# A change to a kernel

A Trainium2 kernel in raw Bass. Each change is traced through the code before it is run; then its result is given, and at the end why.

## The inputs

From the reference program:

~~~python
kernel_name = 'mk_lm_tower_d1_tok_ids2048_r4_aa84c8'
~~~

The reference program's inputs, by name, type and shape:

~~~text
x: int32 [8, 1024]
L0_tok_frequencies: float32 [50257, 64]
L0_tok_phases: float32 [50257, 64]
L0_tok_amplitudes: float32 [50257, 64]
L0_tok_W_proj: float32 [512, 128]
L0_tok_b_proj: float32 [512]
L0_tok_token_bias: float32 [50257, 512]
L0_attn_q_w: float32 [512, 512]
L0_attn_q_b: float32 [512]
L0_attn_k_w: float32 [512, 512]
L0_attn_k_b: float32 [512]
L0_attn_v_w: float32 [512, 512]
L0_attn_v_b: float32 [512]
L0_attn_o_w: float32 [512, 512]
L0_attn_o_b: float32 [512]
L0_ffn_gate_w: float32 [32, 512]
L0_ffn_bias: float32 [32]
L0_ffn_w_gate: float32 [32, 256, 512]
L0_ffn_w_up: float32 [32, 256, 512]
L0_ffn_w_down: float32 [32, 512, 256]
L0_ffn_sg: float32 [256, 512]
L0_ffn_su: float32 [256, 512]
L0_ffn_sd: float32 [512, 256]
~~~

## The kernel

This version passes the check below. Parts that the changes do not touch are left out, as marked.

~~~python
from contextlib import ExitStack
import concourse.bass as bass
from concourse import mybir
F32 = mybir.dt.float32
BF16 = mybir.dt.bfloat16
I32 = mybir.dt.int32
U32 = mybir.dt.uint32
ALU = mybir.AluOpType
ACT = mybir.ActivationFunctionType
AXX = mybir.AxisListType.X
EXP_LN_TABLES = "natural_log_exp_and_others"
P = 128
NB, T = 8, 1024
D = 512
DC = D // P
NF = 64
H, HD = 16, 32
G = H * HD // P
HG = H // G
NT = T // P
E, TOPK, INNER, CAP = 32, 6, 256, 192
MC = INNER // P
HALF = T // 2
# ... lines 24 to 27 left out
NROW = NF * 3 + D
XROW = D + 1 + E
TOKENS = NB * T
SLOT_T = CAP // 2
NEG = -1e30
def wait_from_1(eng, sem, value):
    if isinstance(value, int) and value <= 0:
        return
    eng.wait_ge(sem, value)
# ... lines 37 to 41 left out
        self.eng, self.sem, self.before, self.n = eng, sem, before, 0
    def done(self, instruction):
        instruction.then_inc(self.sem, 1)
        self.n += 1
# ... lines 46 to 55 left out
def embed(nc, io, dram):
    with ExitStack() as ctx:
        def sb(name, shape, dt=F32):
            return ctx.enter_context(nc.sbuf_tensor("e_" + name, shape, dt))
        def sem(name):
            return ctx.enter_context(nc.semaphore("e_" + name))
        w_proj = sb("w_proj", [P, D])
# ... lines 63 to 68 stand in the diff
        empty_slots = sb("empty_slots", [SLOT_T, 2, XROW])
        spare = sb("spare", [SLOT_T, 2])
        index_all = sb("index_all", [P, NB * NT], I32)
        index = sb("index", [P, 2, NT], I32)
        rows = [sb(f"rows{p}", [P, NT, NROW]) for p in range(2)]
        theta = sb("theta", [P, NT, NF])
# ... lines 75 to 79 left out
        waves_t = sb("waves_t", [P, NT, P])
        hidden = [sb(f"hidden{p}", [P, NT, D]) for p in range(2)]
        stats = sb("stats", [P, NT, 6])
        moments = sb("moments", [P, NT, 2])
# ... lines 84 to 86 left out
        ps_wave = [ctx.enter_context(nc.psum_tensor(f"e_ps_wave{p}", [P, 512], F32)) for p in range(2)]
        ps_hid = [ctx.enter_context(nc.psum_tensor(f"e_ps_hid{p}", [P, 512], F32)) for p in range(2)]
        ps_tr = [ctx.enter_context(nc.psum_tensor(f"e_ps_tr{p}", [P, 512], F32)) for p in range(2)]
        consts_in = sem("consts_in")
        slots_set = sem("slots_set")
        slots_out = sem("slots_out")
# ... lines 93 to 99 stand in the diff
        wave_ps_full = sem("wave_ps_full")
        waves_t_done = sem("waves_t_done")
# ... lines 102 to 118 left out
        def _(sp):
# ... lines 120 to 127 left out
            with sp.Fori(0, NB // 2) as pair:
# ... lines 129 to 132 left out
                for p in range(2):
                    b = pair * 2 + p
                    sp.wait_ge(residual_done, NT * (b + 1))
                    sp.dma_start(dram["hidden"][b].rearrange("(t p) d -> p t d", p=P),
                                 hidden[p][:]).then_inc(hidden_out[p], 16)
                    sp.wait_ge(normed_t_done, NT * (b + 1) + TWO)
                    sp.dma_start(dram["normed_t"][b], normed_t[p][:]).then_inc(normed_out[p], 16)
            sp.dma_start(io["out"][TOKENS:TOKENS + CAP, :].rearrange("(j p) x -> p j x", p=SLOT_T),
                         empty_slots[:, :, 0:D]).then_inc(slots_out, 16)
            sp.wait_ge(slots_out, 16 * (E + 1))
            for p in range(2):
                sp.wait_ge(hidden_out[p], 16 * (NB // 2) + 16)
                sp.wait_ge(normed_out[p], 16 * (NB // 2) + 16)
        @block.gpsimd
# ... lines 147 to 152 stand in the diff
            nc.gpsimd.tensor_copy(empty_slots[:, :, D], spare[:]).then_inc(slots_set, 1)
            with pool.Fori(0, NB // 2) as pair:
                for p in range(2):
                    b = pair * 2 + p
                    pool.wait_ge(rows_free[p], pair + 1)
                    nc.gpsimd.tensor_copy(index[:, p, :], index_all[:, bass.ds(b * NT, NT)]).then_inc(index_done, 1)
                    wait_apart(pool, index_done, b + 1, passed)
                    for t in range(NT):
# ... lines 161 to 172 stand in the diff
                        pool.wait_ge(normed_done, NT * b + t + 1)
                        nc.gpsimd.tensor_tensor(hidden[p][:, t, :], hidden[p][:, t, :], b_out[:],
                                                ALU.add).then_inc(residual_done, 1)
        @block.vector
        def _(dve):
            for p in range(2):
                dve.sem_inc(rows_free[p], 1)
            dve.sem_inc(hidden_done, TWO)
            dve.wait_ge(consts_in, 16 * N_CONSTS)
            with dve.Fori(0, NB // 2) as pair:
                for p in range(2):
# ... lines 184 to 203 left out
                    nc.vector.scalar_tensor_tensor(angle_abs[:], angle[:], -1.0, angle[:], ALU.mult, ALU.max).then_inc(angles_done, 1)
                    dve.wait_ge(sines_done, 2 * b + 2)
                    dve.wait_ge(wave_ps_full, 2 * b + TWO)
# ... lines 207 to 213 stand in the diff
                        nc.vector.tensor_tensor(hidden[p][:, t, :], ps_hid[t % 2][:], rows[p][:, t, 3 * NF:NROW],
                                                ALU.add).then_inc(hidden_done, 1)
                        dve.wait_ge(hidden_done, NT * b + t + 1 + TWO)
                        chain.done(nc.vector.bn_stats(stats[:, t, :], hidden[p][:, t, :]))
                        chain.wait_apart(passed)
                        chain.done(nc.vector.bn_aggr(moments[:, t, :], stats[:, t, :]))
                    chain.wait()
                    nc.vector.tensor_copy(deviation[:], moments[:, :, 1]).then_inc(variance_done, 1)
                    dve.sem_inc(rows_free[p], 1)
# ... lines 223 to 231 left out
        def _(act):
            act.sem_inc(waves_t_done, 1)
            act.sem_inc(normed_t_done, TWO)
            with act.Fori(0, NB // 2) as pair:
                for p in range(2):
# ... lines 237 to 250 left out
                    for t in range(NT):
                        act.wait_ge(tr_ps_full, NT * b + t + 5)
                        nc.scalar.activation(normed_t[p][:, :, t * P:(t + 1) * P],
                                             ps_tr[t % 2][:].rearrange("p (c m) -> p c m", c=DC),
                                             ACT.Identity).then_inc(normed_t_done, 1)
        @block.tensor
        def _(pe):
            pe.sem_inc(tr_ps_full, 4)
# ... lines 259 to 264 stand in the diff
                    pe.wait_ge(waves_done, b + 1)
                    pe.wait_ge(waves_t_done, 2 * b + 1)
                    for t in range(NT):
                        mm = nc.tensor.transpose(ps_wave[t // 4][:, (t % 4) * P:(t % 4 + 1) * P], waves[:, t, :], ident[:])
                        if t % 4 == 3:
                            mm.then_inc(wave_ps_full, 1)
# ... lines 271 to 277 stand in the diff
                        pe.wait_ge(normed_t_done, NT * b + t + 1)
                        for c in range(DC):
                            mm = nc.tensor.transpose(ps_tr[t % 2][:, c * P:(c + 1) * P],
                                                     normed[:, t % 4, c * P:(c + 1) * P], ident[:])
                        mm.then_inc(tr_ps_full, 1)
ITEMS = [(half, j, h) for half in range(2) for j in range(NT * (half + 1) // 2) for h in range(HG)]
N_ITEMS = len(ITEMS)
HALF_ITEMS = HG * NT // 2
LAG = 3
# ... lines 287 to 292 stand in the diff
N_ROW_USES = len(ROWS) + 2
PROJECTIONS = [("q", 0), ("k", 0), ("q", 1), ("k", 1), ("v", 0), ("v", 1)]
N_PROJ = len(PROJECTIONS)
QUARTERS = 4
Q_SLOTS = 11
def plan(step_projects, tail):
# ... lines 299 to 311 left out
    if step_projects:
        first = 2 if tail else 0
# ... lines 314 to 322 left out
def attend(nc, io, dram):
    with ExitStack() as ctx:
        def sb(name, shape, dt=F32):
            return ctx.enter_context(nc.sbuf_tensor("a_" + name, shape, dt))
        def ps(name):
            return ctx.enter_context(nc.psum_tensor("a_" + name, [P, 512], F32))
        def sem(name):
            return ctx.enter_context(nc.semaphore("a_" + name))
# ... lines 331 to 337 left out
        ident, ident_b = sb("ident", [P, P]), sb("ident_b", [P, P], BF16)
# ... lines 339 to 342 left out
        token = sb("token", [P, 2])
# ... lines 344 to 350 left out
        attn_t = sb("attn_t", [P, G, T])
        exact = [sb(f"exact{p}", [P, HALF]) for p in range(2)]
        rest = sb("rest", [P, HALF])
        hi, mid, lo = ([sb(f"{n}{p}", [P, HALF], BF16) for p in range(2)] for n in ("hi", "mid", "lo"))
        row_max = sb("row_max", [P, NT, HG, 2])
        max_cols = sb("max_cols", [P, NT, P], BF16)
        max_rows = sb("max_rows", [P, T], BF16)
# ... lines 358 to 364 stand in the diff
        rstd, variance, square = sb("rstd", [P, 2]), sb("variance", [P, 2]), sb("square", [P, 2])
        gate_e = sb("gate_e", [P, 2 * P])
        inner_t = sb("inner_t", [P, MC, 2 * P])
        minus_abs, plus, soft_e, soft_w, soft_ln, soft, score, ranked, chosen = (
# ... lines 369 to 375 stand in the diff
        chosen_b, counts_b = sb("chosen_b", [P, 2, E], BF16), sb("counts_b", [P, 2, E], BF16)
        counts = sb("counts", [P, E])
        ps_rows = [ps(f"ps_rows{k}") for k in range(2)]
        ps_scores = [ps(f"ps_scores{k}") for k in range(2)]
        ps_attn, ps_sum = ps("ps_attn"), ps("ps_sum")
        ps_dense = [ps(f"ps_dense{k}") for k in range(2)]
        consts_in, consts_made = sem("consts_in"), sem("consts_made")
        normed_in = sem("normed_in")
        dense_full = [sem(f"dense_full{k}") for k in range(2)]
        dense_free = [sem(f"dense_free{k}") for k in range(2)]
        hi_done, rest_done, mid_done, lo_done = (sem(n) for n in ("hi_done", "rest_done", "mid_done", "lo_done"))
        q_parts_out, k_parts_out, stacks_in = sem("q_parts_out"), sem("k_parts_out"), sem("stacks_in")
        rows_full, rows_done, max_done, max_rows_in = (
# ... lines 389 to 395 stand in the diff
        var_done, rstd_log, rstd_guessed, normed_done = (
# ... lines 397 to 400 left out
        counted, placed, scattered, rows_free = (sem(n) for n in ("counted", "placed", "scattered", "rows_free"))
# ... lines 402 to 414 left out
        def dense_before(s, tails, n):
            return N_PROJ // 2 * (s + 1) + PER_QUARTER * QUARTERS // 2 * tails + n // 2
        def shape(n):
            half, j, h = ITEMS[n]
# ... lines 419 to 428 left out
        def number_of(uses, kind, arg):
            return next(n for slot in uses for k, a, n in slot if (k, a) == (kind, arg))
        block = ctx.enter_context(nc.Block())
        @block.sync
        def _(sp):
# ... lines 434 to 443 left out
            def write_parts(s, p, k):
                cols = slice(k // 2 * HALF, (k // 2 + 1) * HALF)
# ... lines 446 to 451 left out
            def read_stacks(s, p, k):
                cols = slice(k // 2 * HALF, (k // 2 + 1) * HALF)
# ... lines 454 to 492 left out
            def step(s, g, p, b=None, last=False, tail_b=None):
                uses = plan(not last, tail_b is not None)
                if tail_b is not None:
                    for j in range(2):
                        load_hidden(tail_b, 0, j)
                if not last:
                    stacks(s + 1, 1 - p)
                if g == 2 and b is not None:
                    sp.wait_ge(dense_full[1], dense_before(s, b, 0) + N_PROJ // 2)
                    load_normed(b + 1)
                if tail_b is not None:
                    for q in range(QUARTERS - 1):
                        tail(s, tail_b, q, uses)
                if not last:
                    move_maxima(s + 1, 1 - p)
                if tail_b is not None:
                    tail(s, tail_b, QUARTERS - 1, uses)
# ... lines 510 to 519 left out
            for j in range(2):
                load_hidden(NB - 1, 0, j)
            for q in range(QUARTERS):
                tail(FINAL - 1, NB - 1, q, plan(False, True))
            for j in range(2):
                sp.wait_ge(out_stored[j], FREE + 16 * QUARTERS * NB)
            sp.wait_ge(scattered, SCATTERS * QUARTERS * NB)
# ... lines 527 to 533 stand in the diff
            nc.gpsimd.memset(row_max[:], NEG)
            nc.gpsimd.memset(counts[:], 0.0).then_inc(consts_made, 1)
# ... lines 536 to 542 left out
            def scatter(b, q):
                wait_apart(pool, placed, QUARTERS * b + q + 1, passed)
# ... lines 545 to 552 stand in the diff
                uses = plan(not last, tail_b is not None)
                for n in range(N_ITEMS):
                    for kind, arg, _ in uses[n]:
# ... lines 556 to 562 stand in the diff
            with pool.Fori(0, NB - 1) as b:
                for g in (1, 2, 3):
                    step(b * G + g)
                step(b * G + G, tail_b=b)
            for g in (1, 2, 3):
# ... lines 568 to 573 stand in the diff
            act.wait_ge(consts_in, 16 * N_CONSTS)
            nc.scalar.mul(q_b[:], q_b[:], SCALE).then_inc(consts_made, 1)
            act.wait_ge(consts_made, N_MADE)
            def take_projection(s, g, k, bank, before):
                wait_from_1(act, rest_done, 4 * s + k - 1)
                act.wait_ge(dense_full[bank], before + 1)
                bias, scale = (q_b, SCALE) if k % 2 == 0 else (k_b, 1.0)
                nc.scalar.activation(exact[k % 2][:], ps_dense[bank][:], ACT.Identity, bias=bias[:, g:g + 1],
                                     scale=scale).then_inc(dense_free[bank], 1)
            def soften(s, n):
                width = shape(n)[4]
                wait_from_1(act, attn_added, N_ITEMS * s + n - N_PROBS + 1)
# ... lines 586 to 591 stand in the diff
                act.wait_ge(rstd_log, x + 1)
                nc.scalar.activation(rstd[:], rstd[:], ACT.Exp, scale=-0.5).then_inc(rstd_guessed, 1)
            def take_turned(j, bank, before):
                act.wait_ge(dense_full[bank], before + 1)
                nc.scalar.activation(rows_t[:, :, j * P:(j + 1) * P],
                                     ps_dense[bank][:].rearrange("p (c m) -> p c m", c=DC),
                                     ACT.Identity).then_inc(dense_free[bank], 1)
            def soften_gate(x, m, bank, before):
                wait_from_1(act, inner_done, MC * x + m)
                act.wait_ge(dense_full[bank], before + 1)
                nc.scalar.activation(gate_e[:], ps_dense[bank][:, 0:2 * P], ACT.Exp, scale=-1.0).then_inc(gate_e_done, 1)
# ... lines 603 to 612 left out
            def dense(s, g, tails, slot, tail_b):
                for kind, arg, n in slot:
# ... lines 615 to 624 left out
                    elif kind == "turn":
                        take_turned(j, bank, before)
                    elif kind == "route":
                        soft_plus(x)
                    elif kind == "up":
# ... lines 630 to 649 stand in the diff
        def _(dve):
            dve.wait_ge(consts_in, 16 * N_CONSTS)
            nc.vector.tensor_copy(ident_b[:], ident[:])
            nc.vector.tensor_copy(before_b[:], before_f)
            nc.vector.tensor_scalar(mask_b[:], before_f, NEG, None, ALU.mult)
# ... lines 655 to 683 left out
            def maxima(s):
                dve.wait_ge(rows_done, N_ROW_USES * s + len(ROWS))
                cols = max_cols[:].rearrange("p i (h d) -> p i h d", d=HD)[:, :, :, 0]
                nc.vector.tensor_tensor(cols, row_max[:, :, :, 0], row_max[:, :, :, 1], ALU.max).then_inc(max_done, 1)
                wait_from_1(dve, max_rows_in, 16 * HG * s)
# ... lines 689 to 702 stand in the diff
                nc.vector.tensor_tensor(hidden[j][:], ps_dense[bank][:], hidden[j][:], ALU.add).then_inc(dense_free[bank], 1)
                dve.wait_ge(dense_free[bank], before + 1)
                chain.done(nc.vector.bn_stats(stats[:, j, :], hidden[j][:]))
                chain.wait_apart(passed)
                chain.done(nc.vector.bn_aggr(moments[:, j, :], stats[:, j, :]))
# ... lines 708 to 714 stand in the diff
                chain.done(nc.vector.tensor_tensor(square[:], square[:], variance[:], ALU.mult))
                chain.wait()
                chain.done(nc.vector.tensor_scalar(square[:], square[:], -0.5, 1.5, ALU.mult, ALU.add))
                chain.wait()
                chain.done(nc.vector.tensor_tensor(rstd[:], rstd[:], square[:], ALU.mult))
# ... lines 720 to 726 stand in the diff
                dve.wait_ge(dense_full[bank], before + 1)
                chain.done(nc.vector.tensor_scalar(plus[:], logits, 0.0, None, ALU.max))
# ... lines 729 to 747 left out
            def choose(x, chain):
# ... lines 749 to 775 left out
                for j in range(2):
                    chain.done(nc.vector.tensor_copy(counts_b[:, j, :], counts[:]))
                    chain.wait()
                    instruction = nc.vector.tensor_tensor(counts[:], counts[:], chosen[:, j, :], ALU.add)
                    if j == 0:
                        chain.done(instruction)
# ... lines 782 to 788 stand in the diff
                                        ALU.mult).then_inc(dense_free[bank], 1)
                chain.done(nc.vector.tensor_tensor(chosen[:], chosen[:], score[:], ALU.mult))
                chain.wait()
                chain.done(nc.vector.tensor_reduce(total[:], chosen[:], AXX, ALU.add))
                dve.wait_ge(dense_free[bank], before + 1)
                chain.done(nc.vector.tensor_reduce(place[:], at_top[:], AXX, ALU.add))
                chain.wait()
                chain.done(nc.vector.reciprocal(total_inv[:], total[:]))
                chain.done(nc.vector.tensor_scalar(over[:], place[:], float(CAP), float(E * CAP), ALU.is_ge, ALU.mult))
                chain.done(nc.vector.scalar_tensor_tensor(place[:], top_f[:, :, 0:TOPK], float(CAP), place[:],
# ... lines 799 to 807 stand in the diff
                nc.vector.tensor_copy(place_i[:], place[:]).then_inc(placed, 1)
            def gate(x, m, bank, before, chain):
                g, u = ps_dense[bank][:, 0:2 * P], ps_dense[bank][:, 2 * P:4 * P]
                dve.wait_ge(gate_e_done, MC * x + m + 1)
                chain.done(nc.vector.tensor_scalar(gate_e[:], gate_e[:], 1.0, None, ALU.add))
                chain.wait()
                chain.done(nc.vector.reciprocal(gate_e[:], gate_e[:]))
                chain.wait()
                chain.done(nc.vector.tensor_tensor(gate_e[:], g, gate_e[:], ALU.mult))
                chain.wait()
                nc.vector.tensor_tensor(gate_e[:], u, gate_e[:], ALU.mult).then_inc(dense_free[bank], 1)
# ... lines 819 to 823 left out
            def dense(s, g, p, tails, slot, tail_b, chains):
                for kind, arg, n in slot:
# ... lines 826 to 845 left out
                        if j == 1:
                            choose(x, chain)
# ... lines 848 to 859 stand in the diff
                for n in range(N_ITEMS):
# ... lines 861 to 875 stand in the diff
                        maxima(s + 1)
            for k, (kind, half) in enumerate(PROJECTIONS):
                if kind == "v":
                    take_values(0, 0, 0, half, k % 2, k // 2)
# ... lines 880 to 884 left out
            step(0, 0, 0, 0, first=True)
            with dve.Fori(0, NB - 1) as b:
                for g in (1, 2, 3):
                    step(b * G + g, g, g % 2, b)
# ... lines 889 to 895 stand in the diff
                dense(FINAL - 1, 0, 0, NB - 1, slot, NB - 1, chains)
        @block.tensor
        def _(pe):
            pe.wait_ge(consts_in, 16 * N_CONSTS)
            pe.wait_ge(consts_made, N_MADE)
            def project(s, g, kind, half, bank, before):
                wait_from_1(pe, dense_free[bank], before)
                w = {"q": q_w, "k": k_w, "v": v_w}[kind]
                if kind == "v":
                    for t in range(NT // 2):
                        tile = half * NT // 2 + t
                        for c in range(DC):
                            mm = nc.tensor.matmul(ps_dense[bank][:, t * P:(t + 1) * P], normed_t[:, c, tile * P:(tile + 1) * P],
                                                  w[:, c, g * P:(g + 1) * P], start=(c == 0), stop=(c == DC - 1))
                else:
                    for c in range(DC):
                        mm = nc.tensor.matmul(ps_dense[bank][:], w[:, c, g * P:(g + 1) * P],
# ... lines 913 to 922 left out
            def turn_maxima(s):
                pe.wait_ge(max_done, s + 1)
                for k in range(2):
                    pe.wait_ge(rows_done, N_ROW_USES * s + len(ROWS) + k - 1)
                    for i in range(NT // 2):
                        mm = nc.tensor.matmul(ps_rows[k][:, i * P:(i + 1) * P], max_cols[:, k * NT // 2 + i, :],
                                              ident_b[:], start=True, stop=True)
                    mm.then_inc(rows_full, 1)
            def scores(s, p, n):
                half, j, h, i0, width = shape(n)
                if n == 0:
                    pe.wait_ge(max_rows_in, 16 * HG * (s + 1))
                wait_from_1(pe, exp_done, N_ITEMS * s + n - 1)
# ... lines 936 to 941 left out
            def attend_item(s, p, n, tails):
                half, j, h, i0, width = shape(n)
                if n == 0:
# ... lines 945 to 951 stand in the diff
                last_j = (half + 1) * NT // 2 - 1
                nc.tensor.matmul(ps_attn[heads, at], values[p][:, j, heads], probs[n % N_PROBS][:, 0:width],
                                 start=(j == 0), stop=(j == last_j))
                nc.tensor.matmul(ps_sum[heads, at], ones[:], probs[n % N_PROBS][:, 0:width],
                                 start=(j == 0), stop=(j == last_j)).then_inc(attn_added, 1)
            def out_project(b, q, j, bank, before):
                wait_from_1(pe, dense_free[bank], before)
                pe.wait_ge(heads_done, 2 * G * b + 2 * G - (1 if q < QUARTERS // 2 else 0))
                tile = 2 * q + j
                for g in range(G):
# ... lines 962 to 972 stand in the diff
                for j in range(2):
                    for c in range(DC):
                        mm = nc.tensor.matmul(ps_dense[bank][:, j * E:(j + 1) * E], rows_t[:, c, j * P:(j + 1) * P],
                                              router_w[:, c, :], start=(c == 0), stop=(c == DC - 1))
                mm.then_inc(dense_full[bank], 1)
            def up(m, bank, before):
                wait_from_1(pe, dense_free[bank], before)
                for k, w in enumerate((sg, su)):
                    for c in range(DC):
                        mm = nc.tensor.matmul(ps_dense[bank][:, k * 2 * P:(k + 1) * 2 * P], w[:, c, m * P:(m + 1) * P],
                                              rows_t[:, c, :], start=(c == 0), stop=(c == DC - 1))
                mm.then_inc(dense_full[bank], 1)
            def down(x, j, bank, before):
                wait_from_1(pe, dense_free[bank], before)
                pe.wait_ge(inner_done, MC * (x + 1))
                for m in range(MC):
                    mm = nc.tensor.matmul(ps_dense[bank][:], inner_t[:, m, j * P:(j + 1) * P], sd[:, m, :],
                                          start=(m == 0), stop=(m == MC - 1))
                mm.then_inc(dense_full[bank], 1)
            def count_earlier(x, bank, before):
# ... lines 993 to 996 left out
                nc.tensor.matmul(ps_dense[bank][:, 0:2 * E], ones_b[:], counts_b[:].rearrange("p j e -> p (j e)"),
                                 start=False, stop=True).then_inc(dense_full[bank], 1)
            def dense(s, g, tails, uses, slot, tail_b):
                for kind, arg, n in slot:
# ... lines 1001 to 1005 left out
                    x = tail_b * QUARTERS + q
# ... lines 1007 to 1013 stand in the diff
                            pe.wait_ge(dense_free[n_turn % 2], dense_before(s, tails, n_turn) + 1)
# ... lines 1015 to 1017 left out
                    elif kind == "down":
# ... lines 1019 to 1021 left out
            def step(s, g, p, tails, first=False, last=False, tail_b=None, b_next=None):
                uses = plan(not last, tail_b is not None)
                for n in range(N_ITEMS):
                    scores(s, p, n)
                    if not last:
                        for k in row_items(n):
                            row_scores(s + 1, 1 - p, k)
                    if n >= LAG:
                        attend_item(s, p, n - LAG, tails)
                    elif not first:
                        attend_item(s - 1, 1 - p, N_ITEMS + n - LAG, tails)
                    if b_next is not None and n == 0:
                        pe.wait_ge(normed_in, 16 * (b_next + 1))
                    dense(s, (g + 1) % G, tails, uses, uses[n], tail_b)
                    if n == MAX_SLOT and not last:
                        turn_maxima(s + 1)
# ... lines 1038 to 1052 left out
            uses = plan(False, True)
            for slot in uses:
                dense(FINAL - 1, 0, NB - 1, uses, slot, NB - 1)
def experts(nc, io, dram):
    with ExitStack() as ctx:
        def sb(name, shape, dt=F32):
            return ctx.enter_context(nc.sbuf_tensor("x_" + name, shape, dt))
        def sem(name):
            return ctx.enter_context(nc.semaphore("x_" + name))
        ident = sb("ident", [P, P])
        w_gate, w_up = ([sb(f"{n}{p}", [P, DC, INNER]) for p in range(2)] for n in ("w_gate", "w_up"))
        w_down = [sb(f"w_down{p}", [P, MC, D]) for p in range(2)]
        rows = [sb(f"rows{p}", [SLOT_T, 2, XROW]) for p in range(2)]
# ... lines 1066 to 1071 left out
        ps_turn, ps_up, ps_y = ([ctx.enter_context(nc.psum_tensor(f"x_{n}{k}", [P, 512], F32)) for k in range(2)]
                                for n in ("ps_turn", "ps_up", "ps_y"))
        ident_in = sem("ident_in")
        rows_in, up_in, down_in = ([sem(f"{n}{p}") for p in range(2)] for n in ("rows_in", "up_in", "down_in"))
        turn_full, rows_t_done, up_full, gate_e_done = (
            sem(n) for n in ("turn_full", "rows_t_done", "up_full", "gate_e_done"))
        gate_step, inner_done, marks_done, down_full, y_done, added = (
# ... lines 1079 to 1107 left out
        def _(pe):
            def turn(e, pair, p):
                pe.wait_ge(rows_in[p], 16 * (pair + 1))
                for j in range(2):
                    wait_from_1(pe, rows_t_done, 2 * (e - 1) + j + 1)
                    for c in range(DC):
                        mm = nc.tensor.transpose(ps_turn[j][:, c * SLOT_T:(c + 1) * SLOT_T],
                                                 rows[p][:, j, c * P:(c + 1) * P], ident[0:SLOT_T, 0:SLOT_T])
                    mm.then_inc(turn_full, 1)
            def expert(pair, p, last=False):
# ... lines 1118 to 1120 left out
                for m in range(MC):
                    wait_from_1(pe, inner_done, MC * (e - 1) + m + 1)
                    for k, w in enumerate((w_gate[p], w_up[p])):
                        for c in range(DC):
# ... lines 1125 to 1132 stand in the diff
                    wait_from_1(pe, y_done, 2 * (e - 1) + j + 1)
                    for m in range(MC):
                        mm = nc.tensor.matmul(ps_y[j][0:SLOT_T, :], inner_t[p][:, m, j * SLOT_T:(j + 1) * SLOT_T],
                                              w_down[p][:, m, :], start=(m == 0), stop=(m == MC - 1))
                    mm.then_inc(down_full, 1)
# ... lines 1138 to 1143 stand in the diff
            def take_turned(e, p):
                for j in range(2):
                    act.wait_ge(turn_full, 2 * e + j + 1)
                    nc.scalar.activation(rows_t[p][:, :, j * SLOT_T:(j + 1) * SLOT_T],
                                         ps_turn[j][:, 0:DC * SLOT_T].rearrange("p (c m) -> p c m", c=DC),
                                         ACT.Identity).then_inc(rows_t_done, 1)
# ... lines 1150 to 1159 left out
        def _(dve):
# ... lines 1161 to 1165 left out
            def expert(pair, p, last=False):
                e = pair * 2 + p
                chain = Chain(dve, gate_step, 3 * MC * e)
                for m in range(MC):
                    g, u = ps_up[m][:, 0:CAP], ps_up[m][:, CAP:2 * CAP]
                    dve.wait_ge(gate_e_done, MC * e + m + 1)
                    chain.done(nc.vector.tensor_scalar(gate_e[m][:], gate_e[m][:], 1.0, None, ALU.add))
                    chain.wait()
                    chain.done(nc.vector.reciprocal(gate_e[m][:], gate_e[m][:]))
                    chain.wait()
# ... lines 1176 to 1190 stand in the diff
                e = pair * 2 + p
                for j in range(2):
                    wait_apart(pool, y_done, 2 * e + j + 1, passed)
                    wait_apart(pool, added, 16 * (2 * e + j), passed)
                    nc.gpsimd.indirect_dma_start(
                        io["out"], bass.IndirectOffsetOnAxis(ap=index[p][:, j:j + 1], axis=0), y[p][:, j, :],
                        None, compute_op=ALU.add).then_inc(added, 16)
            for_experts(pool, add)
            pool.wait_ge(added, 32 * E)
def build(nc, io):
    dram = {
        "hidden": nc.dram_tensor("d_hidden", (NB, T, D), F32, kind="Internal").ap(),
        "normed_t": nc.dram_tensor("d_normed_t", (NB, P, DC, T), F32, kind="Internal").ap(),
        "slots": nc.dram_tensor("d_slots", (E, CAP, XROW), F32, kind="Internal").ap(),
        "q_parts": nc.dram_tensor("d_q_parts", (2, HG, 3, HD, T), BF16, kind="Internal").ap(),
        "k_parts": nc.dram_tensor("d_k_parts", (2, HG, 4, HD, T), BF16, kind="Internal").ap(),
# ... lines 1207 to 1210 left out
def layout(inputs):
    import numpy as np
    a = {k: np.asarray(v) for k, v in inputs.items()}
    def rows(v):
# ... lines 1215 to 1262 left out
~~~

## The check

Each version is built for the chip and then run in the instruction-level simulator with its race detector on. The run must end, and the outputs must be finite and agree with the reference within bounds. A version can fail by a data race, a semaphore race, a deadlock, NaN or inf, wrong values, a read of memory that it has not written, or a refusal by the build. The simulator fills memory that was never written with NaN and refuses most reads of bytes that still belong to an earlier tile. The race detector takes semaphore waits and drains, with what follows from them, as order. Queue order serves between TensorE's matmuls and transposes, except in the row-tile case below; on another engine it does not order a compute instruction's write after an earlier compute instruction's read, whatever the distance. It also counts as data races, when nothing orders them, two engines on one PSUM bank and 32-partition quadrant, reads included; two matmuls from different row tiles of one tiling mode into one bank and quadrant; and two Pool instructions in which different Q7 cores both read or both write the same 16 partitions, the cores being counted from each operand's start partition. A wait on an engine's compute instruction covers its earlier compute instructions. Most reads of SBUF or PSUM bytes last written under another tensor's name are refused, padding included.

## Change 1, to the kernel above

~~~diff
--- before.py
+++ after.py
@@ -63,6 +63,7 @@
         ident = sb("ident", [P, P])
         b_proj = sb("b_proj", [P, D])
         b_out = sb("b_out", [P, D])
+        one_row = sb("one_row", [1, P])
         position = sb("position", [P, NT])
         half_pi = sb("half_pi", [P, 1])
         eps = sb("eps", [P, 1])
@@ -93,7 +94,6 @@
         index_done = sem("index_done")
         rows_in = [sem(f"rows_in{p}") for p in range(2)]
         rows_free = [sem(f"rows_free{p}") for p in range(2)]
-        bias_added = sem("bias_added")
         angles_done = sem("angles_done")
         sines_done = sem("sines_done")
         waves_done = sem("waves_done")
@@ -147,6 +147,7 @@
         def _(pool):
             nc.gpsimd.memset(half_pi[:], TWO_PI / 4)
             nc.gpsimd.memset(eps[:], EPS)
+            nc.gpsimd.memset(one_row[:], 1.0)
             nc.gpsimd.memset(empty_slots[:], 0.0).then_inc(slots_set, 1)
             pool.wait_ge(consts_in, 16 * N_CONSTS)
             pool.wait_ge(slots_set, 1)
@@ -161,12 +162,6 @@
                         nc.gpsimd.indirect_dma_start(
                             rows[p][:, t, :], None, io["table"],
                             bass.IndirectOffsetOnAxis(ap=index[:, p, t:t + 1], axis=0)).then_inc(rows_in[p], 16)
-                for p in range(2):
-                    b = pair * 2 + p
-                    pool.wait_ge(rows_in[p], 16 * NT * (pair + 1))
-                    nc.gpsimd.tensor_tensor(rows[p][:, :, 3 * NF:NROW], rows[p][:, :, 3 * NF:NROW],
-                                            b_proj[:].unsqueeze(1).broadcast_to((P, NT, D)),
-                                            ALU.add).then_inc(bias_added, 1)
                 for p in range(2):
                     b = pair * 2 + p
                     for t in range(NT):
@@ -207,7 +202,6 @@
                     nc.vector.tensor_tensor(waves[:, :, 0:NF], sines[:, :, 0, :], amp, ALU.mult)
                     nc.vector.tensor_tensor(waves[:, :, NF:2 * NF], sines[:, :, 1, :], amp,
                                             ALU.mult).then_inc(waves_done, 1)
-                    dve.wait_ge(bias_added, b + 1)
                     dve.wait_ge(hidden_out[p], 16 * pair + 16)
                     for t in range(NT):
                         dve.wait_ge(hid_ps_full, NT * b + t + 2)
@@ -259,6 +253,7 @@
             pe.sem_inc(wave_ps_full, TWO)
             pe.sem_inc(hid_ps_full, 1)
             pe.wait_ge(consts_in, 16 * N_CONSTS)
+            pe.wait_ge(slots_set, 1)
             with pe.Fori(0, NB // 2) as pair:
                 for p in range(2):
                     b = pair * 2 + p
@@ -271,7 +266,8 @@
                     for t in range(NT):
                         pe.wait_ge(waves_t_done, 2 * b + t // 4 + 2)
                         pe.wait_ge(hidden_done, NT * b + t + 1)
-                        nc.tensor.matmul(ps_hid[t % 2][:], waves_t[:, t, :], w_proj[:], start=True,
+                        nc.tensor.matmul(ps_hid[t % 2][:], waves_t[:, t, :], w_proj[:], start=True, stop=False)
+                        nc.tensor.matmul(ps_hid[t % 2][:], one_row[:], b_proj[0:1, :], start=False,
                                          stop=True).then_inc(hid_ps_full, 1)
                     for t in range(NT):
                         pe.wait_ge(normed_done, NT * b + t + 1)
@@ -287,6 +283,7 @@
 FINAL = G * NB
 SOFT_LEAST = 2.0 ** -62
 N_PROBS = 3
+PIECES = HALF // P
 ROWS = [(i, h, c) for i in range(NT) for h in range(HG) for c in range(1 + (i >= NT // 2))]
 ROWS_FROM, ROWS_TO = 16, 42
 MAX_SLOT = 44
@@ -358,7 +355,7 @@
         unused = sb("unused", [P, 2, HALF], BF16)
         sum_inv = sb("sum_inv", [P, HALF])
         hidden = [sb(f"hidden{j}", [P, D]) for j in range(2)]
-        rows = sb("rows", [P, 2, XROW])
+        rows = [sb(f"rows{p}", [P, 2, XROW]) for p in range(2)]
         rows_t = sb("rows_t", [P, DC, 2 * P])
         stats = sb("stats", [P, 2, 6])
         moments = sb("moments", [P, 2, 2])
@@ -369,7 +366,7 @@
             sb(n, [P, 2, E]) for n in ("minus_abs", "plus", "soft_e", "soft_w", "soft_ln", "soft", "score",
                                        "ranked", "chosen"))
         top, top_at, top_f = sb("top", [P, 2, 8]), sb("top_at", [P, 2, 8], U32), sb("top_f", [P, 2, 8])
-        is_top, at_top = sb("is_top", [P, 2, TOPK, E]), sb("at_top", [P, 2, TOPK, E])
+        is_top, at_top = sb("is_top", [P, 2, TOPK, E], BF16), sb("at_top", [P, 2, TOPK, E])
         place, over = sb("place", [P, 2, TOPK]), sb("over", [P, 2, TOPK])
         place_i = sb("place_i", [P, 2, TOPK], I32)
         total, total_inv = sb("total", [P, 2]), sb("total_inv", [P, 2])
@@ -389,7 +386,7 @@
             sem(n) for n in ("rows_full", "rows_done", "max_done", "max_rows_in"))
         scores_full, exp_done, attn_added = (
             sem(n) for n in ("scores_full", "exp_done", "attn_added"))
-        sums_inverted, heads_done = sem("sums_inverted"), sem("heads_done")
+        heads_taken, sums_inverted, heads_done = sem("heads_taken"), sem("sums_inverted"), sem("heads_done")
         hidden_in = [sem(f"hidden_in{j}") for j in range(2)]
         out_stored = [sem(f"out_stored{j}") for j in range(2)]
         tail_step = sem("tail_step")
@@ -527,7 +524,7 @@
         @block.gpsimd
         def _(pool):
             slot_rows = dram["slots"].rearrange("e c x -> (e c) x")
-            pool.sem_inc(rows_free, 1)
+            pool.sem_inc(rows_free, 2)
             nc.gpsimd.memset(ones[:], 1.0)
             nc.gpsimd.memset(ones_b[:], 1.0)
             nc.gpsimd.memset(max_cols[:], 0.0)
@@ -545,8 +542,9 @@
                 for j in range(2):
                     for k in range(TOPK):
                         nc.gpsimd.indirect_dma_start(
-                            slot_rows, bass.IndirectOffsetOnAxis(ap=place_i[:, j, k:k + 1], axis=0), rows[:, j, :],
+                            slot_rows, bass.IndirectOffsetOnAxis(ap=place_i[:, j, k:k + 1], axis=0), rows[q % 2][:, j, :],
                             None, bounds_check=E * CAP - 1, oob_is_err=False).then_inc(scattered, 16)
+            def scatter_through(b, q):
                 pool.wait_ge(scattered, SCATTERS * (QUARTERS * b + q + 1))
                 pool.sem_inc(rows_free, 1)
             def step(s, last=False, tail_b=None):
@@ -556,7 +554,12 @@
                         if kind in ("q", "k"):
                             split(s + 1, 2 * arg + (kind == "k"))
                     if tail_b is not None and n > 0 and n % Q_SLOTS == 0:
-                        scatter(tail_b, n // Q_SLOTS - 1)
+                        q = n // Q_SLOTS - 1
+                        if q > 0:
+                            scatter_through(tail_b, q - 1)
+                        scatter(tail_b, q)
+                if tail_b is not None:
+                    scatter_through(tail_b, QUARTERS - 1)
             for k in range(4):
                 split(0, k)
             step(0)
@@ -568,6 +571,7 @@
                 step((NB - 1) * G + g, last=(g == G - 1))
             for q in range(QUARTERS):
                 scatter(NB - 1, q)
+                scatter_through(NB - 1, q)
         @block.scalar
         def _(act):
             act.preload_act_table_set(EXP_LN_TABLES)
@@ -586,6 +590,14 @@
                 act.wait_ge(scores_full, N_ITEMS * s + n + 1)
                 nc.scalar.activation(probs[n % N_PROBS][:, 0:width], ps_scores[n % 2][:, 0:width],
                                      ACT.Exp).then_inc(exp_done, 1)
+            def take_heads(s, g, half, items, waits=()):
+                wait_from_1(act, heads_done, 2 * s + half)
+                for semaphore, value in waits:
+                    act.wait_ge(semaphore, value)
+                act.wait_ge(attn_added, items)
+                nc.scalar.activation(sum_inv[:], ps_sum[:], ACT.Identity)
+                nc.scalar.activation(attn_t[:, g, half * HALF:(half + 1) * HALF], ps_attn[:],
+                                     ACT.Identity).then_inc(heads_taken, 1)
             def guess_rstd(x):
                 act.wait_ge(var_done, x + 1)
                 nc.scalar.activation(rstd[:], variance[:], ACT.Ln).then_inc(rstd_log, 1)
@@ -630,20 +642,30 @@
                         soften_gate(x, j, bank, before)
                         if j == 0:
                             guess_root(x)
-            def step(s, g, tails, last=False, tail_b=None):
+            def step(s, g, tails, first=False, last=False, tail_b=None):
                 uses = plan(not last, tail_b is not None)
                 for n in range(N_ITEMS):
                     soften(s, n)
+                    if n == LAG - 1 and not first:
+                        waits = [(dense_full[k], dense_before(s, tails, 0)) for k in range(2)] if g == 1 else ()
+                        take_heads(s - 1, (g - 1) % G, 1, N_ITEMS * s, waits)
+                    if n == HALF_ITEMS + LAG - 1:
+                        waits = ()
+                        if tail_b is not None:
+                            n_out = number_of(uses, "out", (1, 1))
+                            waits = [(dense_full[n_out % 2], dense_before(s, tails, n_out) + 1)]
+                        take_heads(s, g, 0, N_ITEMS * s + HALF_ITEMS, waits)
                     dense(s, (g + 1) % G, tails, uses[n], tail_b)
             for k, (kind, half) in enumerate(PROJECTIONS[:4]):
                 take_projection(0, 0, 2 * half + (kind == "k"), k % 2, k // 2)
-            step(0, 0, 0)
+            step(0, 0, 0, first=True)
             with act.Fori(0, NB - 1) as b:
                 for g in (1, 2, 3):
                     step(b * G + g, g, b)
                 step(b * G + G, 0, b, tail_b=b)
             for g in (1, 2, 3):
                 step((NB - 1) * G + g, g, NB - 1, last=(g == G - 1))
+            take_heads(FINAL - 1, G - 1, 1, N_ITEMS * FINAL)
             for slot in plan(False, True):
                 dense(FINAL - 1, 0, NB - 1, slot, NB - 1)
         @block.vector
@@ -689,14 +711,15 @@
                 for k in range(2):
                     dve.wait_ge(rows_full, N_ROW_USES * s + len(ROWS) + k + 1)
                     nc.vector.tensor_copy(max_rows[:, k * HALF:(k + 1) * HALF], ps_rows[k][:]).then_inc(rows_done, 1)
-            def take_heads(s, g, half, items, waits=()):
-                dve.wait_ge(attn_added, items)
-                nc.vector.reciprocal(sum_inv[:], ps_sum[:]).then_inc(sums_inverted, 1)
-                dve.wait_ge(sums_inverted, 2 * s + half + 1)
-                for semaphore, value in waits:
-                    dve.wait_ge(semaphore, value)
-                nc.vector.tensor_tensor(attn_t[:, g, half * HALF:(half + 1) * HALF], ps_attn[:], sum_inv[:],
-                                        ALU.mult).then_inc(heads_done, 1)
+            def divide_heads(s, g, half, piece):
+                cols = slice(piece * P, (piece + 1) * P)
+                heads = attn_t[:, g, half * HALF + piece * P:half * HALF + (piece + 1) * P]
+                dve.wait_ge(heads_taken, 2 * s + half + 1)
+                nc.vector.reciprocal(sum_inv[:, cols], sum_inv[:, cols]).then_inc(sums_inverted, 1)
+                dve.wait_ge(sums_inverted, PIECES * (2 * s + half) + piece + 1)
+                instruction = nc.vector.tensor_tensor(heads, heads, sum_inv[:, cols], ALU.mult)
+                if piece == PIECES - 1:
+                    instruction.then_inc(heads_done, 1)
             def add_residual(x, j, bank, before, chain):
                 dve.wait_ge(hidden_in[j], 16 * (x + 1))
                 dve.wait_ge(dense_full[bank], before + 1)
@@ -708,7 +731,7 @@
                 if j == 1:
                     chain.wait()
                     nc.vector.tensor_scalar(variance[:], moments[:, :, 1], EPS, None, ALU.add).then_inc(var_done, 1)
-            def normalise(x, chain):
+            def normalise(x, x_rows, chain):
                 dve.wait_ge(rstd_guessed, x + 1)
                 chain.done(nc.vector.tensor_tensor(square[:], rstd[:], rstd[:], ALU.mult))
                 chain.wait()
@@ -720,7 +743,7 @@
                 chain.wait()
                 dve.wait_ge(rows_free, x + 1)
                 for j in range(2):
-                    nc.vector.tensor_scalar(rows[:, j, 0:D], hidden[j][:], moments[:, j, 0:1], rstd[:, j:j + 1],
+                    nc.vector.tensor_scalar(rows[x_rows][:, j, 0:D], hidden[j][:], moments[:, j, 0:1], rstd[:, j:j + 1],
                                             ALU.subtract, ALU.mult).then_inc(normed_done, 1)
             def soft_parts(x, bank, before, chain):
                 logits = ps_dense[bank][:, 0:2 * E].rearrange("p (j e) -> p j e", j=2)
@@ -782,7 +805,7 @@
                         chain.wait()
                     else:
                         instruction.then_inc(counted, 1)
-            def find_places(x, bank, before, chain):
+            def find_places(x, x_rows, bank, before, chain):
                 earlier = ps_dense[bank][:, 0:2 * E].rearrange("p (j e) -> p j e", j=2)
                 dve.wait_ge(dense_full[bank], before + 1)
                 nc.vector.tensor_tensor(at_top[:], is_top[:], earlier.unsqueeze(2).broadcast_to((P, 2, TOPK, E)),
@@ -799,9 +822,9 @@
                                                           ALU.mult, ALU.add))
                 chain.wait()
                 for j in range(2):
-                    chain.done(nc.vector.tensor_scalar(rows[:, j, D + 1:XROW], chosen[:, j, :], total_inv[:, j:j + 1],
+                    chain.done(nc.vector.tensor_scalar(rows[x_rows][:, j, D + 1:XROW], chosen[:, j, :], total_inv[:, j:j + 1],
                                                        ROUTED_SCALE, ALU.mult, ALU.mult))
-                chain.done(nc.vector.tensor_copy(rows[:, :, D], token[:]))
+                chain.done(nc.vector.tensor_copy(rows[x_rows][:, :, D], token[:]))
                 chain.done(nc.vector.tensor_tensor(place[:], place[:], over[:], ALU.add))
                 chain.wait()
                 nc.vector.tensor_scalar(token[:], token[:], float(2 * P), None, ALU.add)
@@ -848,12 +871,12 @@
                     elif kind == "down":
                         add_shared(j, bank, before)
                     elif kind == "place":
-                        find_places(x, bank, before, chain)
+                        find_places(x, q % 2, bank, before, chain)
                         assert chain.n == TAIL_STEPS, chain.n
             def tail_slot(n, tail_b, chains):
                 if tail_b is not None and n % Q_SLOTS == 2 and n // Q_SLOTS < QUARTERS:
                     q = n // Q_SLOTS
-                    normalise(tail_b * QUARTERS + q, chains[q])
+                    normalise(tail_b * QUARTERS + q, q % 2, chains[q])
             def step(s, g, p, tails, first=False, last=False, tail_b=None):
                 uses = plan(not last, tail_b is not None)
                 chains = {}
@@ -861,15 +884,10 @@
                     if not last:
                         for k in row_items(n):
                             row_maximum(s + 1, k)
-                    if n == LAG - 1 and not first:
-                        waits = [(dense_full[k], dense_before(s, tails, 0)) for k in range(2)] if g == 1 else ()
-                        take_heads(s - 1, (g - 1) % G, 1, N_ITEMS * s, waits)
-                    if n == HALF_ITEMS + LAG - 1:
-                        waits = ()
-                        if tail_b is not None:
-                            n_out = number_of(uses, "out", (1, 1))
-                            waits = [(dense_full[n_out % 2], dense_before(s, tails, n_out) + 1)]
-                        take_heads(s, g, 0, N_ITEMS * s + HALF_ITEMS, waits)
+                    if LAG <= n < LAG + PIECES and not first:
+                        divide_heads(s - 1, (g - 1) % G, 1, n - LAG)
+                    if HALF_ITEMS + LAG <= n < HALF_ITEMS + LAG + PIECES:
+                        divide_heads(s, g, 0, n - HALF_ITEMS - LAG)
                     tail_slot(n, tail_b, chains)
                     dense(s, (g + 1) % G, 1 - p, tails, uses[n], tail_b, chains)
                     if n == MAX_SLOT and not last:
@@ -889,7 +907,8 @@
                 step(b * G + G, 0, 0, b, tail_b=b)
             for g in (1, 2, 3):
                 step((NB - 1) * G + g, g, g % 2, NB - 1, last=(g == G - 1))
-            take_heads(FINAL - 1, G - 1, 1, N_ITEMS * FINAL)
+            for piece in range(PIECES):
+                divide_heads(FINAL - 1, G - 1, 1, piece)
             chains = {}
             for n, slot in enumerate(plan(False, True)):
                 tail_slot(n, NB - 1, chains)
@@ -945,7 +964,7 @@
                     for k in range(2):
                         wait_from_1(pe, dense_free[k], dense_before(s, tails, 0))
                 if n % HALF_ITEMS == 0 and n <= HALF_ITEMS:
-                    wait_from_1(pe, heads_done, 2 * s + half)
+                    wait_from_1(pe, heads_taken, 2 * s + half)
                 pe.wait_ge(exp_done, N_ITEMS * s + n + 1)
                 at = slice(i0 - half * HALF, i0 - half * HALF + width)
                 heads = slice(h * HD, (h + 1) * HD)
@@ -962,11 +981,11 @@
                     mm = nc.tensor.matmul(ps_dense[bank][:], attn_t[:, g, tile * P:(tile + 1) * P], o_w[:, g, :],
                                           start=(g == 0), stop=(g == G - 1))
                 mm.then_inc(dense_full[bank], 1)
-            def turn(x, j, bank, before):
+            def turn(x, x_rows, j, bank, before):
                 wait_from_1(pe, dense_free[bank], before)
                 pe.wait_ge(normed_done, 2 * x + j + 1)
                 for c in range(DC):
-                    mm = nc.tensor.transpose(ps_dense[bank][:, c * P:(c + 1) * P], rows[:, j, c * P:(c + 1) * P], ident[:])
+                    mm = nc.tensor.transpose(ps_dense[bank][:, c * P:(c + 1) * P], rows[x_rows][:, j, c * P:(c + 1) * P], ident[:])
                 mm.then_inc(dense_full[bank], 1)
             def route(bank, before):
                 wait_from_1(pe, dense_free[bank], before)
@@ -1007,7 +1026,7 @@
                     if kind == "out":
                         out_project(tail_b, q, j, bank, before)
                     elif kind == "turn":
-                        turn(x, j, bank, before)
+                        turn(x, q % 2, j, bank, before)
                     elif kind == "route":
                         for k in range(2):
                             n_turn = number_of(uses, "turn", (q, k))
@@ -1125,8 +1144,11 @@
                             mm = nc.tensor.matmul(ps_up[m][:, k * CAP:(k + 1) * CAP], w[:, c, m * P:(m + 1) * P],
                                                   rows_t[p][:, c, :], start=(c == 0), stop=(c == DC - 1))
                     mm.then_inc(up_full, 1)
+                if not (isinstance(pair, int) and pair == 0 and p == 0):
+                    down(e - 1, pair + p - 1, 1 - p)
                 if not last:
                     turn(e + 1, pair + p, 1 - p)
+            def down(e, pair, p):
                 pe.wait_ge(down_in[p], 16 * (pair + 1))
                 pe.wait_ge(inner_done, MC * (e + 1))
                 for j in range(2):
@@ -1138,6 +1160,7 @@
             pe.wait_ge(ident_in, 16)
             turn(0, 0, 0)
             for_experts(pe, expert)
+            down(E - 1, E // 2 - 1, 1)
         @block.scalar
         def _(act):
             act.preload_act_table_set(EXP_LN_TABLES)
@@ -1176,15 +1199,21 @@
                     chain.done(nc.vector.tensor_tensor(gate_e[m][:], g, gate_e[m][:], ALU.mult))
                     chain.wait()
                     nc.vector.tensor_tensor(inner_t[p][:, m, :], u, gate_e[m][:], ALU.mult).then_inc(inner_done, 1)
+                if not (isinstance(pair, int) and pair == 0 and p == 0):
+                    weigh(e - 1, 1 - p)
                 if not last:
                     take_marks(e + 1, pair + p, 1 - p)
+            def weigh(e, p):
                 dve.wait_ge(marks_done, e + 1)
+                if not (isinstance(e, int) and e < 2):
+                    dve.wait_ge(added, 32 * (e - 1))
                 for j in range(2):
                     dve.wait_ge(down_full, 2 * e + j + 1)
                     nc.vector.tensor_scalar(y[p][:, j, :], ps_y[j][0:SLOT_T, :], weight[p][:, j:j + 1], None,
                                             ALU.mult).then_inc(y_done, 1)
             take_marks(0, 0, 0)
             for_experts(dve, expert)
+            weigh(E - 1, 1)
         @block.gpsimd
         def _(pool):
             def add(pair, p, last=False):
~~~

### Trace

1. The diff, hunk by hunk.
 - embed: new `one_row` [1, P]; `bias_added` removed; a Pool memset of `one_row` ahead of `slots_set`; the Pool bias add removed; the DVE wait on `bias_added` removed; PE waits `slots_set` and adds a K=1 matmul into `ps_hid[t % 2]`.
 - attend, storage: `PIECES` = 512 / 128 = 4; `rows` becomes two buffers; `is_top` becomes BF16; new semaphore `heads_taken`.
 - attend, Pool: `rows_free` starts at 2; `scatter` is split into issue and `scatter_through`.
 - attend, ACT: `take_heads` copies `ps_sum` and `ps_attn` into `sum_inv` and `attn_t`.
 - attend, DVE: `divide_heads` by pieces; `normalise` and `find_places` take `x_rows`.
 - attend, PE: waits `heads_taken`; `turn` takes `x_rows`.
 - experts: `down` and `weigh` run one expert later; DVE waits `added`.

2. `one_row`: who writes it before PE reads it? `nc.gpsimd.memset(one_row[:], 1.0)` precedes `nc.gpsimd.memset(empty_slots[:], 0.0).then_inc(slots_set, 1)`, and PE has `pe.wait_ge(slots_set, 1)`. A wait on that increment covers earlier Pool work, and the second increment comes from the later copy. `b_proj` is a loaded constant, covered by `consts_in`. Closed.

3. The accumulation into `ps_hid`: the first matmul has `start=True, stop=False`, the second `start=False`, both [128, 512] fp32, one full bank. The Trainium skill's PSUM page says a matmul without `first_mm` adds where the bit is set, and matmuls complete in program order. The pair alternates a 128-row and a K=1 operand, which are not two row tiles of one tiling mode. `hid_ps_full` rises once per t, as before. The sum is `wave @ w_proj + b_proj`, to which DVE adds the row.

4. Removing the Pool add takes away a Pool wait on `rows_in` and a DVE wait on `bias_added`. DVE reads `amp` for this p before that point, in partly omitted lines. Those columns arrive by the same gathers, and the removed Pool add touched only `3 * NF:NROW`, so a DVE arrival wait is implied but not printed. The reuse of `index[:, p, :]` then follows `rows_free[p]`, raised by DVE.

5. The heads: ACT waits `attn_added`, copies both banks, and increments `heads_taken` once. PE's first item of a half waits for `2 * s + half` of it, so bank reuse follows the copies. For s=0, half 0 the wait is 0; for half 1 it is 1; for s=1, half 0 it is 2. DVE waits `2 * s + half + 1`. Each piece's reciprocal raises `sums_inverted`: 4 per half, and the wait `4 * (2 * s + half) + piece + 1` runs 1 to 4, then 5 to 8. `heads_done` rises only on piece 3, so ACT's `wait_from_1(act, heads_done, 2 * s + half)` covers every read of `sum_inv` before it is overwritten. The two-bank conflict between ACT and PE is therefore ordered.

6. Does the heads loop lock? N_ITEMS = 4 * (4 + 8) = 48 and HALF_ITEMS = 16. ACT takes the old half at n=2, after `soften(s, 2)`; PE issues the last old item at n=2, needing an `exp_done` already given; DVE divides at n=3..6. For half 0 these are n=18 and n=19..22. No cycle appears in the printed order.

7. `rows` as two buffers: `normalise` waits `rows_free >= x + 1`. With the start at 2, x=0 needs 1, x=1 needs 2, and x=2 needs 3, which is scatter 0 finished. Buffer `q % 2` is reused two quarters later, so `rows` itself is ordered. The count wait `SCATTERS * (QUARTERS * b + q + 1)` is taken before the next scatter is issued, so increments of two quarters never mix.

8. What else did the old `rows_free` order? `scatter` also reads `bass.IndirectOffsetOnAxis(ap=place_i[:, j, k:k + 1], axis=0)`, and `place_i = sb("place_i", [P, 2, TOPK], I32)` remains one buffer. It is written by `nc.vector.tensor_copy(place_i[:], place[:]).then_inc(placed, 1)`. Before the change, x=1 needed `rows_free >= 2` with a start of 1, so scatter 0 was complete before quarter 1 began on DVE.

9. After the change, by hand: quarter 0 writes `place_i`, `placed` = 1, and Pool at n=11 issues 12 DMAs. DVE's `normalise` of quarter 1, at n=13, passes on `rows_free` = 2 with nothing finished. Pool's `scatter_through(0)` stands at n=22, immediately ahead of `scatter(1)`, and `scatter(1)` itself needs `placed` = 2. So DVE's quarter 1 write of `place_i` neither waits for scatter 0 nor follows anything Pool does after its wait on scatter 0.

10. Could another wait in `find_places` close it? Its printed lines wait `dense_full[bank]`, `dense_free[bank]` and `chain`, and the diff shows every line from the place computation to the copy. `normalise` waits only `rstd_guessed` and `rows_free`. `dense_full` comes from PE, whose `turn` waits `normed_done`, not `scattered`. Lines of `choose` are left out, but the only visible raise that follows `scattered` is `rows_free`, one quarter late. Even a Pool split issued after the scatter says nothing of DMA completion: the Trainium skill's DMA page gives the completion semaphore as the ordering available.

11. The middle trips repeat it: x=2 needs `rows_free` = 3, scatter 0, while scatter 1 may still read `place_i`. In the final loop, `scatter_through(NB - 1, q)` directly follows each scatter, yet DVE still needs only the scatter two quarters back.

12. `is_top` in BF16 holds comparison results 0 and 1, exact there; `at_top` stays F32. In experts, `y[p]` for e is written after `added >= 32 * (e - 1)`, which is experts 0 to e-2 added; e=2 needs 32. `inner_t[p]` for e follows `up_full` of e, issued after `down(e - 2)` on PE. No earlier failure shows there.

13. Weighing: the heads hand-off closes on printed waits, and the embed bias on printed waits and the arrival wait that step 4 takes as implied. The single `place_i` under a two-deep `rows_free` does not: a DVE write and the scatter DMAs' reads of the same SBUF bytes have no order from quarter 1 of the first tail. A detector that works from waits should report it whatever the timing. The forecast is a data race on `place_i`.

Verdict before the run: it fails with a data race (chance of passing: 6 in 100).

### Result

The version failed with a data race.

~~~text
RaceCondition: Single-core race (core 0)
WRITE(a_place_i) without proper synchronization with prior op READ(a_place_i) that updates a_scattered to 16, but this WRITE only waited on a_scattered >= 0.
Prior Instruction I-2023 :  PL DMACopy out=[dt.float32@d_slots_set:[[545, 6144], [1, 545]]] in=[dt.float32@a_rows0_set:[[1090, 128], [1, 545]], dt.int32@a_place_i_set:[[12, 128], [1, 1]], R[Pool_val_6143_2021]] queue=qPoolDynamic mode=Copy oob_is_err=False cce_op=AluOpType.bypass single_packet=False ant_dge_precooked=False  update:S[a_scattered]+=16
Current Instruction I-6546 : DVE TensorCopy out=[dt.int32@a_place_i_set:[[12, 128], [1, 12]]] in=[dt.float32@a_place_set:[[12, 128], [1, 12]]]  update:S[a_placed]++1
~~~

## Trying a fix

Steps 8 and 9 found it: I-6546 is DVE's `place_i` copy, I-2023 a scatter reading `a_rows0` and `a_place_i`, and `a_scattered >= 0` means no wait. Two `place_i` buffers fit the two-deep `rows_free`. `weigh` now stands directly before `take_marks`, whose lines are left out, so the print does not show whether `weight` reuse is ordered.

~~~diff
--- before.py
+++ after.py
@@ -369,5 +369,5 @@
         is_top, at_top = sb("is_top", [P, 2, TOPK, E], BF16), sb("at_top", [P, 2, TOPK, E])
         place, over = sb("place", [P, 2, TOPK]), sb("over", [P, 2, TOPK])
-        place_i = sb("place_i", [P, 2, TOPK], I32)
+        place_i = [sb(f"place_i{p}", [P, 2, TOPK], I32) for p in range(2)]
         total, total_inv = sb("total", [P, 2]), sb("total_inv", [P, 2])
         chosen_b, counts_b = sb("chosen_b", [P, 2, E], BF16), sb("counts_b", [P, 2, E], BF16)
@@ -543,5 +543,5 @@
                     for k in range(TOPK):
                         nc.gpsimd.indirect_dma_start(
-                            slot_rows, bass.IndirectOffsetOnAxis(ap=place_i[:, j, k:k + 1], axis=0), rows[q % 2][:, j, :],
+                            slot_rows, bass.IndirectOffsetOnAxis(ap=place_i[q % 2][:, j, k:k + 1], axis=0), rows[q % 2][:, j, :],
                             None, bounds_check=E * CAP - 1, oob_is_err=False).then_inc(scattered, 16)
             def scatter_through(b, q):
@@ -829,5 +829,5 @@
                 chain.wait()
                 nc.vector.tensor_scalar(token[:], token[:], float(2 * P), None, ALU.add)
-                nc.vector.tensor_copy(place_i[:], place[:]).then_inc(placed, 1)
+                nc.vector.tensor_copy(place_i[x_rows][:], place[:]).then_inc(placed, 1)
             def gate(x, m, bank, before, chain):
                 g, u = ps_dense[bank][:, 0:2 * P], ps_dense[bank][:, 2 * P:4 * P]
@@ -1202,4 +1202,5 @@
                 if not (isinstance(pair, int) and pair == 0 and p == 0):
                     weigh(e - 1, 1 - p)
+                    dve.wait_ge(y_done, 2 * e)
                 if not last:
                     take_marks(e + 1, pair + p, 1 - p)
~~~

Quarter x passes `rows_free >= x + 1` only after scatter x - 2, the last reader of its `place_i` buffer. The extra tensor costs 48 bytes a partition before padding. The `y_done` wait counts DVE's own two raises per expert, so it cannot lock, and it orders `weight` reads before the likely writes in `take_marks`. Left-out expert loads and marks, not reached by the failed run, are the remaining risk. Chance of passing: 77 in 100.

The patched version passed the check.

The run confirms that two `place_i` buffers under `rows_free` order the scatter's reads; it was not run on a chip. That part cures the fault and keeps the change's overlap. The `y_done` wait rests on a guess at the left-out `take_marks`. No run showed a race on `weight`, so it is order not shown to be needed. No other printed place calls for mending.

## Why change 1 failed

The deciding rule, from the message, is that a write must be ordered after the completion of the DMA that reads the bytes, here by a wait on its semaphore or on a raise that follows such a wait, as `rows_free` does. The Trainium skill's DMA page likewise makes the completion semaphore the ordering available. Before the change the credit was 1, so x=1 needed scatter 0 complete, which covered `place_i` too. On a chip nothing holds the offsets until they are read, so rows could go to wrong slots; that is not run.

The trace in hindsight. The forecast was right. Step 9 decided it, and the message confirms it. Step 10 is false in "`normalise` waits only `rstd_guessed` and `rows_free`": its printed lines also call `chain.wait()`. The finding stands, since that chain counts DVE's own steps. Step 8 overstates in "before quarter 1 began on DVE": `add_residual` and the first steps of `normalise` come ahead of `dve.wait_ge(rows_free, x + 1)`, so the old order held only for what follows that wait, the writes of `rows` and `place_i` among it. Steps 4 and 10 lean on left-out lines, the arrival wait for `rows` and the body of `choose`. The patched version settles for the check the hand-offs of steps 2 to 7, which it keeps unchanged. It settles those of step 12 only with the added `y_done` wait in place.

To carry over. When a buffer gets a second copy and its free semaphore a second credit, list every other buffer the old credit protected, here the offset tile read by the same indirect DMAs, and check that each is doubled too or is still ordered by some other wait or chain of waits.
